# A change to a kernel

A Trainium2 kernel in raw Bass. Each change is traced through the code before it is run; then its result is given, and at the end why.

## The inputs

From the reference program:

~~~python
kernel_name = 'mk_early_fusion_d1_tok_img768_r4_8e5db4'
~~~

The reference program's inputs, by name, type and shape:

~~~text
x: float32 [2, 3, 64, 64]
txt: float32 [2, 32, 192]
L0_tok_W0: float32 [64, 48]
L0_tok_b0: float32 [64]
L0_tok_W1: float32 [64, 192]
L0_tok_b1: float32 [64]
L0_tok_W2: float32 [64, 768]
L0_tok_b2: float32 [64]
L0_tok_Wf: float32 [192, 192]
L0_tok_bf: float32 [192]
L0_tok_idx0: int32 [4096]
L0_tok_idx1: int32 [1024]
L0_tok_idx2: int32 [256]
L0_attn_qkv_w: float32 [192, 576]
L0_attn_qkv_b: float32 [576]
L0_attn_proj_w: float32 [192, 192]
L0_attn_proj_b: float32 [192]
L0_attn_fc1_w: float32 [192, 768]
L0_attn_fc1_b: float32 [768]
L0_attn_fc2_w: float32 [768, 192]
L0_attn_fc2_b: float32 [192]
L0_attn_ln1_w: float32 [192]
L0_attn_ln1_b: float32 [192]
L0_attn_ln2_w: float32 [192]
L0_attn_ln2_b: float32 [192]
L0_ffn_gate_w: float32 [32, 192]
L0_ffn_W1: float32 [32, 192, 512]
L0_ffn_b1: float32 [32, 512]
L0_ffn_W2: float32 [32, 512, 512]
L0_ffn_b2: float32 [32, 512]
L0_ffn_W3: float32 [32, 512, 64]
L0_ffn_b3: float32 [32, 64]
L0_ffn_Wl: float32 [32, 64, 192]
L0_ffn_bl: float32 [32, 192]
~~~

## The kernel

This version passes the check below. Parts that the changes do not touch are left out, as marked.

~~~python
from contextlib import ExitStack
import concourse.bass as bass
from concourse import mybir
ALU = mybir.AluOpType
ACT = mybir.ActivationFunctionType
AX_X = mybir.AxisListType.X
F32 = mybir.dt.float32
BF16 = mybir.dt.bfloat16
I32 = mybir.dt.int32
U32 = mybir.dt.uint32
NBATCH, CH, IMG = 2, 3, 64
TXT = 32
EMB = 64
D = 192
NIMG = IMG * IMG // 16
NTOK = NIMG + TXT
HEAD = 16
HID = 768
E = 32
EHID, BOT = 512, 64
LEVELS = ((1, 5, 6), (2, 3, 24), (4, 1, 96))
TC = 96
NC = NBATCH * NTOK // TC
CPB = NTOK // TC
NT = NBATCH * NTOK
DH = D // 2
HPH = D // 2 // 16
SLOTS = 128
GROUP = 32
LOAD_DMAS, LOADS = 6, 2
LANES = SLOTS // GROUP
EPS, EPS_ATTN = 1e-5, 1e-8
SCORE_BANK = (7, 7, 7, 6, 6, 4)
SHARES = ((0, 2), (2, 3), (3, 5), (5, 6))
KV_BANK, Q_BANK, KVS_BANK = (4, 5, 6, 6, 0, 5), (7, 0, 2, 3), (1, 7)
ATTEND_BANK, TURN_BANK = (4, 5, 4, 4, 5, 4), (1, 7, 1, 6, 7, 6)
MAXB = (2 * NT + E * (GROUP - 1)) // GROUP // LANES + 1
NSB = MAXB + 1
SHARED = 11584
FIRST, EARLY = 6, 10
WBUF, WBUF_2 = FIRST + LANES, 11
HALF = EHID // 2
# ... lines 43 to 45 left out
ARENA = WBUF * EXPERT_N + LANES * (EXPERT_N + EXPERT_N2)
# ... lines 47 to 49 left out
LOADED = EARLY + -(-(E - EARLY) // LOADS) * LOADS
NQ = 42
GROUPS = [(4 * g, min(4, NQ - 4 * g)) for g in range(11)]
PAIRS = [(2 * i, 0 if i < 16 else 1 if i < 20 else 2) for i in range(21)]
def dram_views(a):
    x = a["x"]
    v = {}
    v["x0"] = x.rearrange("b c y (h w) -> (y h) (b c) w", h=2)
    v["x1"] = x.rearrange("b c (p i) (h w) -> h p (b c) i w", i=2, h=4)
    v["x2"] = x.rearrange("b c (p i) (h w) -> h p (b c) i w", i=4, h=8)
    v["i0"] = a["L0_tok_idx0"].rearrange("(t p g) -> p t g", t=2, p=128)
    v["i1"] = a["L0_tok_idx1"].rearrange("(p k) -> p k", k=8)
    v["i2"] = a["L0_tok_idx2"].rearrange("(p k) -> p k", k=2)
    return v
def column(ap):
    return ap.rearrange("(n o) -> n o", o=1)
def row(ap):
    return ap.rearrange("(o n) -> o n", o=1)
def fusion_kernel(nc, a, out):
    rows = nc.dram_tensor("expert_rows", [(MAXB + 3) * SLOTS, D], F32, kind="Internal").ap()
    answers = nc.dram_tensor("expert_answers", [2 * NT + SLOTS, D], F32, kind="Internal").ap()
    dv = dram_views(a)
    out_chunks = out.rearrange("b (c p) d -> (b c) p d", p=TC)
    with ExitStack() as ctx:
        def sb(name, shape, dt=F32):
            return ctx.enter_context(nc.sbuf_tensor(name, shape, dt))
        def sem(name):
            return ctx.enter_context(nc.semaphore(name))
# ... lines 78 to 83 left out
            def carve(name, shape):
                n = 1
                for k in shape[1:]:
                    n *= k
                at[0] += n
                assert at[0] <= end, name
                v = shared[0:shape[0], at[0] - n:at[0]]
                if len(shape) == 3:
                    return v.rearrange("p (a b) -> p a b", b=shape[2])
                return v.rearrange("p (a b c) -> p a b c", b=shape[2], c=shape[3]) if len(shape) == 4 else v
# ... lines 94 to 100 left out
        bank = [ctx.enter_context(nc.psum_tensor(f"bank{i}", [128, 512], F32)) for i in range(8)]
# ... lines 102 to 170 left out
        bzT = sb("bzT", [BOT, SLOTS])
        bh1 = sb("bh1", [SLOTS, 4, 128]); bh2 = norm_room[:, 0:EHID].rearrange("s (k p) -> s k p", k=4)
        bh1T, bh2T = (an_room[:, i * EHID:(i + 1) * EHID].rearrange("p (k s) -> p k s", k=4) for i in range(2))
        eb_bf = sb("eb_bf", [3 * E, BIASES], BF16); own = sb("own", [3 * E, LANES, GROUP], BF16); own_l = sb("own_l", [3 * E, LANES, GROUP], BF16)
        b3_of = sb("b3_of", [BOT, TC])
        base = an
        slot_no = sb("slot_no", [TC, SLOTS], BF16); group_no = sb("group_no", [TC, 2, NC], BF16); in_sb = sb("in_sb", [TC, 2, NC, NSB], BF16)
        of_token = [r[0:TC, EHID + NC * SLOTS // 2:EHID + NC * SLOTS // 2 + NC * 3 * NSB // 2].bitcast(BF16).rearrange("p (c t n) -> p c t n", c=NC, t=3)
                    for r in (an_room, norm_room)]; trash = sb("trash", [SLOTS, 1])
        lo_d = sb("lo_d", [TC, NC, 2], I32); hi_d = sb("hi_d", [TC, NC, 2], I32); lo_b = sb("lo_b", [TC, NC, 2], BF16); hi_b = sb("hi_b", [TC, NC, 2], BF16)
        at_slot = [r[0:TC, EHID:EHID + NC * SLOTS // 2].bitcast(BF16).rearrange("p (c s) -> p c s", c=NC) for r in (an_room, norm_room)]
        answer_f = sb("answer_f", [SLOTS, NSB]); answer_of = sb("answer_of", [SLOTS, NSB], I32); answer_no = sb("answer_no", [SLOTS, 1], I32); last_answer_no = sb("last_answer_no", [SLOTS, 1], I32)
        picked_y = [work_w2[0:TC, c // 2, 2:4, :].rearrange("p k f -> p (k f)")[:, c % 2 * 2 * D:(c % 2 + 1) * 2 * D].rearrange(
            "p (k d) -> p k d", k=2) for c in range(NC)]
# ... lines 185 to 202 left out
        s_row = sem("slot_numbers_built"); s_hs = sem("slots_onehot_ready")
        s_sc = sem("tokens_scattered"); s_xl = sem("block_loaded"); s_xt = sem("block_turned"); s_xc = sem("block_x_ready")
        s_kl = sem("expert_loaded"); s_w1 = sem("block_w1_done"); s_h1 = [sem(f"block_h1_half_{g}") for g in range(2)]
        s_t1 = sem("block_h1_turned"); s_h1T = [sem(f"block_h1T_half_{g}") for g in range(2)]
        s_w2h = sem("block_w2_half_done"); s_w2 = sem("block_w2_done")
        s_h2 = [sem(f"block_h2_half_{g}") for g in range(2)]; s_t2 = sem("block_h2_turned")
        s_h2T = [sem(f"block_h2T_half_{g}") for g in range(2)]; s_w3 = sem("block_w3_done"); s_z = sem("block_z_copied")
        s_tz = sem("block_z_turned"); s_zT = sem("block_zT_ready"); s_wl = sem("block_wl_done"); s_by = sem("block_y_ready"); s_ys = sem("block_y_stored")
        s_zd = sem("zeros_stored"); s_yfree = sem("block_y_free"); s_b2 = sem("block_biases_done"); s_own = sem("block_owners_ready"); s_eb = sem("biases_split"); s_bl = sem("biases_loaded")
        s_w1c = sem("work_w1_copied"); s_w2a = sem("work_w2_first_half_by_act"); s_w2d = sem("work_w2_first_half_by_dve")
        s_w2b = sem("work_w2_second_half_by_dve"); s_w2e = sem("work_w2_second_half_by_act"); s_w3c = sem("work_w3_copied"); s_wlc = sem("work_wl_copied")
        s_ld = [sem("even_expert_loaded"), sem("odd_expert_loaded")]
        s_nos = sem("slot_and_group_numbers_built"); s_at = sem("answers_placed"); s_ans = sem("answer_numbers_summed"); s_ansc = sem("answer_numbers_ready"); s_ano = sem("answer_numbers_set")
# ... lines 216 to 219 left out
        block = ctx.enter_context(nc.Block())
        def slots(which, at, n, of=0):
            _, found = nc.values_load_multi_w_load_instructions(
                slot_of[0:1, of, bass.ds(at, n)], [which], min_val=0, max_val=(WBUF, WBUF_2)[of] - 1,
                skip_runtime_bounds_check_because="a load's number modulo the length of the ring, worked out by ring_slot")
            return found
        def weights_number(eng, at):
            return eng.value_load(number_of[0:1, bass.ds(at + LANES - 1, 1)], min_val=1, max_val=E)
        def await_weights(eng, number):
            eng.wait_ge(s_kl, number)
            eng.nop(nofuse=True)
        def blocks(eng):
            return eng.value_load(total[0:1, 0:1], min_val=2 * NT // SLOTS, max_val=MAXB)
        def blocks_but(eng, n):
            return eng.value_load(total[0:1, n:n + 1], min_val=2 * NT // SLOTS - n, max_val=MAXB - n)
        def chained(eng, s):
            count = [0]
            def link(ins):
                count[0] += 1
                ins.then_inc(s, 1)
                eng.wait_ge(s, count[0])
            def count_up(ins):
                count[0] += 1
                ins.then_inc(s, 1)
                return count[0]
            return link, count_up
        def load_expert(sp, e, s, s2, loaded, before_second):
            def at(name):
                return a[name][bass.ds(e, 1)]
            def into(p0, p1, at, n):
                return ring[p0:p1, s:s + 1, at:at + n]
            def into_2(p0, p1, at, n):
                return ring_2[p0:p1, s2:s2 + 1, at:at + n]
# ... lines 253 to 260 left out
        def load_answers(eng, c):
            eng.dma_start(picked_y[c], answers[0:2 * NT, :].rearrange("(k c p) d -> c p k d", k=2, c=NC)[c]).then_inc(s_pk[c], 16)
        @block.sync
        def _(sp):
# ... lines 265 to 281 left out
            def tell_loaded(k):
                sp.wait_ge(s_ld[k % 2], (k // 2 + 1) * 16 * LOAD_DMAS)
                sp.nop(nofuse=True).then_inc(s_kl, 1)
            def next_loads(k):
                _, found = nc.values_load_multi_w_load_instructions(
                    load_of[0:1, k:k + LOADS, :].rearrange("p o t -> p (o t)"), [mybir.EngineType.SP])
                return [(nc.s_assert_within(found[3 * i], 0, E - 1, skip_runtime_bounds_check_because="an expert's number, worked out as a rank among all experts"),
                         nc.s_assert_within(found[3 * i + 1], 0, E - 1),
                         nc.s_assert_within(found[3 * i + 2], 0, E - 1)) for i in range(LOADS)]
            for k in range(EARLY):
                if k == FIRST:
                    tell_loaded(k - 1)
                    sp.wait_ge(s_pr, NC)
                load_expert(sp, k, k, k, s_ld[k % 2], lambda: None)
                if k and k != FIRST:
                    tell_loaded(k - 1)
# ... lines 298 to 301 left out
            for k in range(EARLY, E):
                expert, spent, spent_2 = found[(k - EARLY) % LOADS]
                sp.wait_ge(s_w2b, spent)
                sp.nop(nofuse=True)
                sp.wait_ge(s_w2e, spent)
                sp.nop(nofuse=True)
                def wl_copied():
                    sp.wait_ge(s_wlc, spent_2)
                    sp.nop(nofuse=True)
# ... lines 311 to 326 left out
        def _(pool):
# ... lines 328 to 386 left out
            def rstd(to, variance, first, end):
                return pool.tensor_tensor(to[:, first:end], variance[:, first:end], minus_half[0:TC, first:end], ALU.pow)
# ... lines 389 to 405 left out
            def rstd_last(c):
                pool.wait_ge(s_st, NBATCH + 1 + len(SHARES) + c + 1)
                rstd(r1, var_e, c, c + 1).then_inc(s_r, 1)
# ... lines 409 to 424 left out
            def scatter_tokens(chunks):
                for c in chunks:
                    for k in range(2):
                        pool.indirect_dma_start(out=rows[:, :], out_offset=bass.IndirectOffsetOnAxis(ap=dest[:, c, k:k + 1], axis=0),
                                                in_=norm[:, c, :], in_offset=None).then_inc(s_sc, 16)
            def spread_owners(b1, at):
                pool.wait_ge(s_b2, b1)
                pool.nop(nofuse=True)
                pool.tensor_copy(own[:, :, :], owner_T[:, bass.ds(at, LANES)].unsqueeze(2).to_broadcast([3 * E, LANES, GROUP])).then_inc(s_own, 1)
            def fetch_wl(b1, at):
                found = slots(mybir.EngineType.Pool, at, LANES, 1)
                await_weights(pool, weights_number(pool, at))
                pool.wait_ge(s_w3c, b1 + 1)
                pool.nop(nofuse=True)
                pool.wait_ge(s_wl, b1)
                pool.nop(nofuse=True)
                pool.tensor_copy(own_l[:, :, :], owner_T[:, bass.ds(at, LANES)].unsqueeze(2).to_broadcast([3 * E, LANES, GROUP]))
                for j in range(LANES):
                    ins = pool.tensor_copy(work_wl[:, j, :],
                                           ring_2[0:BOT, bass.ds(found[j], 1), WL_AT:WL_AT + D].rearrange("p o f -> p (o f)"))
                ins.then_inc(s_wlc, 1)
            def set_answers(b1):
                pool.tensor_copy(answer_no[:, :], answer_of[:, bass.ds(b1, 1)]).then_inc(s_ano, 1)
            def scatter_answers(b1):
                pool.wait_ge(s_by, b1 + 1)
                pool.nop(nofuse=True)
                pool.wait_ge(s_ano, b1)
                pool.nop(nofuse=True)
                pool.indirect_dma_start(out=answers[:, :], out_offset=bass.IndirectOffsetOnAxis(ap=answer_no[:, 0:1], axis=0),
                                        in_=by[:, :], in_offset=None).then_inc(s_ys, 16)
# ... lines 455 to 460 left out
            scatter_tokens(range(NC - 2, NC))
            nb = blocks(pool)
            spread_owners(2, LANES)
            pool.wait_ge(s_xt, 2)
# ... lines 465 to 471 left out
            def free_y(stored):
                pool.wait_ge(s_ys, stored * 16)
                pool.nop(nofuse=True).then_inc(s_yfree, 1)
            most = blocks_but(pool, 1)
            with pool.Fori(1, most) as stored:
                b1 = pool.snap(stored + 1)
                at = pool.snap(b1 * LANES)
                spread_owners(pool.snap(b1 + 2), pool.snap(at + LANES))
                fetch_wl(pool.snap(b1 + 1), at)
                free_y(stored)
                set_answers(b1)
                scatter_answers(b1)
            pool.tensor_copy(last_answer_no[:, :], answer_of[:, bass.ds(nb, 1)]).then_inc(s_ano, 1)
            pool.wait_ge(s_by, nb + 1)
            pool.nop(nofuse=True)
            pool.wait_ge(s_ano, nb)
            pool.nop(nofuse=True)
            pool.indirect_dma_start(out=answers[:, :], out_offset=bass.IndirectOffsetOnAxis(ap=last_answer_no[:, 0:1], axis=0),
                                    in_=bx[:, :], in_offset=None).then_inc(s_ys, 16)
            pool.wait_ge(s_ys, nb * 16)
            pool.nop(nofuse=True)
        @block.vector
        def _(dve):
# ... lines 495 to 514 left out
            def ring_slot(to, number, wbuf, lap):
                link(dve.tensor_scalar(lap[:, 0, :], number, wbuf + 0.5, 1.0 / wbuf, ALU.is_gt, ALU.add))
                for m in range(2):
                    link(dve.scalar_tensor_tensor(out=lap[:, m + 1, :], in0=number, scalar=(m + 2) * wbuf + 0.5, in1=lap[:, m, :],
                                                  op0=ALU.is_gt, op1=ALU.add))
                link(dve.scalar_tensor_tensor(out=to, in0=lap[:, 2, :], scalar=-float(wbuf), in1=number, op0=ALU.mult, op1=ALU.add))
# ... lines 521 to 541 left out
            def normalise(dst, src, scale, c):
                return dve.tensor_scalar(dst[:, c, :], src[:, c, :], mv[:, c, 0:1], scale[:, c:c + 1],
                                         ALU.subtract, ALU.mult)
            def variance(to, eps, first, end):
                return dve.tensor_scalar(to[:, first:end], mv[:, first:end, 1], eps, None, ALU.add)
# ... lines 547 to 568 left out
            def elu_q(i):
                dve.wait_ge(s_qe, i + 1)
                link(dve.tensor_scalar(qe[:, i % 2, :], qe[:, i % 2, :], 1.0, None, ALU.min))
                b, m = i // 2, i % 2
                dve.scalar_tensor_tensor(out=qT[:, m, b * NTOK:(b + 1) * NTOK], in0=bank[Q_BANK[i]][0:DH, 0:NTOK], scalar=0.0,
                                         in1=qe[:, i % 2, :], op0=ALU.max, op1=ALU.add).then_inc(s_qc, 1)
            def elu_k(c):
                dve.wait_ge(s_ke, c + 1)
                link(dve.tensor_scalar(ke[:, c % 2, :], ke[:, c % 2, :], 1.0, None, ALU.min))
                dve.scalar_tensor_tensor(out=kt[:, c, :], in0=bank[KV_BANK[c]][0:TC, 0:D], scalar=0.0,
                                         in1=ke[:, c % 2, :], op0=ALU.max, op1=ALU.add).then_inc(s_kc, 1)
            def mask_kv(b):
                dve.wait_ge(s_kvs, b + 1)
                g = slice(2 * b, 2 * b + 2)
                kvp = bank[KVS_BANK[b]][0:DH, 0:2 * (DH + 1)].rearrange("p (g n) -> p g n", g=2)
                dve.tensor_tensor(kvx[:, g, 0:DH], kvp[:, :, 0:DH], heads[:, :].unsqueeze(1).to_broadcast([DH, 2, DH]), ALU.mult).then_inc(s_kvc, 1)
                link(dve.tensor_copy(ksum[:, g], kvp[:, :, DH]))
                one_column = heads[:, :].rearrange("p (h d) -> p h d", d=HEAD)[:, :, 0]
                dve.tensor_tensor(kvx[:, g, DH:DH + HPH], one_column.unsqueeze(1).to_broadcast([DH, 2, HPH]),
                                  ksum[:, g].unsqueeze(2).to_broadcast([DH, 2, HPH]), ALU.mult).then_inc(s_kvc, 1)
            def attended(c):
                return bank[ATTEND_BANK[c]][0:TC, 0:2 * (DH + HPH)].rearrange("p (m n) -> p m n", m=2)
# ... lines 591 to 600 left out
            def add_attention(c):
                dve.wait_ge(s_pr, c + 1)
                dve.tensor_tensor(x2t[:, c, :], bank[2 + c % 2][0:TC, 0:D], an[:, c, :], ALU.add).then_inc(s_x2r, 1)
                dve.wait_ge(s_x2r, c + 1)
                return count_up(dve.bn_stats(stats[:, c, :], x2t[:, c, :]))
            def measure(c, done):
                dve.wait_ge(s_dc, done)
                link(dve.bn_aggr(mv[:, c, :], stats[:, c, :]))
                for first, end in SHARES:
                    if end == c + 1:
                        variance(var_e, EPS_ATTN, first, end).then_inc(s_st, 1)
            def normalise_x2(c):
                dve.wait_ge(s_r, NBATCH + 2 + [c < end for _, end in SHARES].index(True))
                normalise(norm, x2t, r2, c).then_inc(s_n, 1)
# ... lines 615 to 648 left out
            def normalise_h3(c):
                dve.wait_ge(s_r, NBATCH + 1 + len(SHARES) + c + 1)
                normalise(norm, h3, r1, c).then_inc(s_n, 1)
# ... lines 652 to 664 left out
            def scores(c):
                return bank[SCORE_BANK[c]][0:TC, c * E:(c + 1) * E]
            def two_best(c0, c1):
                for c in range(c0, c1):
                    dve.wait_ge(s_lg, c + 1)
                    last = dve.max(top[:, c, :], scores(c))
                link(last)
                for c in range(c0, c1):
                    last = dve.max_index(topi[:, c, :], top[:, c, :], scores(c))
                link(last)
            def select(c0, c1):
                for k in range(2):
                    last = dve.tensor_tensor(oneh[:, k, c0:c1, :], iota_slot[0:TC, 0:E].unsqueeze(1).to_broadcast([TC, c1 - c0, E]),
                                             topi[:, c0:c1, k:k + 1].to_broadcast([TC, c1 - c0, E]), ALU.is_equal)
                link(last)
                return dve.tensor_tensor(sel[:, c0:c1, :], oneh[:, 0, c0:c1, :], oneh[:, 1, c0:c1, :], ALU.add)
# ... lines 681 to 711 left out
            link(last)
            with nc.allow_low_precision(reason="whole numbers below 256 are exact in bf16"):
                dve.tensor_reduce(fact[:, :], facts[:, :, :], AX_X, ALU.add).then_inc(s_fact, 1)
            link(dve.tensor_scalar(past[:, :], upto[:, 0, :], part[0:TC, 0:1], None, ALU.is_gt))
# ... lines 716 to 741 left out
            def find_slots(i):
                at = slice(i * SLOTS, (i + 1) * SLOTS)
                for c in range(NC):
                    last = dve.tensor_scalar(hot_slot[:, c, at], slot_row[:, at], dest_f[:, c, 0:1], None, ALU.is_equal)
                link(last)
                for c in range(NC):
                    dve.scalar_tensor_tensor(out=hot_slot[:, c, at], in0=slot_row[:, at], scalar=dest_f[:, c, 1:2], in1=hot_slot[:, c, at],
                                             op0=ALU.is_equal, op1=ALU.add).then_inc(s_hs, 1)
            find_slots(0)
            find_slots(1)
            def copy_turned(dst, src, done):
                for g in range(2):
                    dve.tensor_copy(dst[:, 2 * g:2 * g + 2, :],
                                    src[:, g * 2 * SLOTS:(g + 1) * 2 * SLOTS].rearrange("p (k s) -> p k s", k=2)).then_inc(done[g], 1)
            def copy_h1(b1):
                dve.wait_ge(s_t1, b1)
                dve.nop(nofuse=True)
                copy_turned(bh1T, bank[2], s_h1T)
            def copy_h2(b1):
                dve.wait_ge(s_t2, b1)
                dve.nop(nofuse=True)
                copy_turned(bh2T, bank[3], s_h2T)
            def copy_w2(found, g, j):
                return dve.tensor_copy(work_w2[:, j, 2 * g:2 * g + 2, :].rearrange("p k f -> p (k f)"),
                                       ring[:, bass.ds(found[j], 1), W2_AT + g * 1024:W2_AT + (g + 1) * 1024].rearrange("p o f -> p (o f)"))
            def fetch_w2(found, b1, g, done):
                if b1 is not None:
                    dve.wait_ge((s_w2h, s_w2)[g], b1)
                    dve.nop(nofuse=True)
                for j in range(LANES - 1):
                    ins = copy_w2(found, g, j)
                ins.then_inc(done, 1)
            def fetch_w3(found):
                for j in range(LANES):
                    ins = dve.tensor_copy(work_w3[:, j, :, :].rearrange("p k f -> p (k f)"),
                                          ring_2[:, bass.ds(found[j], 1), W3_AT:W3_AT + 4 * BOT].rearrange("p o f -> p (o f)"))
                ins.then_inc(s_w3c, 1)
            def copy_z(b1):
                dve.wait_ge(s_w3, b1 + 1)
                dve.nop(nofuse=True)
                dve.tensor_copy(bz[:, :], bank[5][:, 0:BOT]).then_inc(s_z, 1)
            def copy_zT(b1, at):
                dve.wait_ge(s_tz, b1)
                dve.nop(nofuse=True)
                dve.tensor_tensor(bzT[0:BOT, :].rearrange("p (j s) -> p j s", j=LANES),
                                  bank[7][0:BOT, 0:SLOTS].rearrange("p (j s) -> p j s", j=LANES),
                                  b3_of[:, bass.ds(at, LANES)].unsqueeze(2).to_broadcast([BOT, LANES, GROUP]), ALU.add).then_inc(s_zT, 1)
            dve.nop(nofuse=True).then_inc(s_w3c, 1)
            dve.nop(nofuse=True).then_inc(s_w2b, 1)
            found = slots(mybir.EngineType.DVE, 0, 2 * LANES)
            await_weights(dve, weights_number(dve, 0))
            fetch_w2(found, None, 0, s_w2d)
            copy_h1(1)
            fetch_w2(found, None, 1, s_w2b)
            dve.wait_ge(s_b3, 1)
            dve.tensor_copy(b3_of[:, :], bank[5][0:BOT, 0:TC])
            ring_slot(slot_of[0:1, 1, 0:TC], bank[6][0:1, NUMBER * TC:(NUMBER + 1) * TC], WBUF_2, lap_2)
            dve.nop(nofuse=True).then_inc(s_slot2, 1)
            dve.wait_ge(s_xt, 2)
            fetch_w3(slots(mybir.EngineType.DVE, 0, LANES, 1))
            dve.tensor_scalar(lo_d[:, :, :], dest[:, :, :], SLOTS - 1, None, ALU.bitwise_and)
            link(dve.tensor_scalar(hi_d[:, :, :], dest[:, :, :], SLOTS.bit_length() - 1, None, ALU.logical_shift_right))
            dve.tensor_copy(lo_b[:, :, :], lo_d[:, :, :])
            link(dve.tensor_copy(hi_b[:, :, :], hi_d[:, :, :]))
            dve.wait_ge(s_nos, 3)
            for k in range(2):
                last = dve.tensor_tensor(in_sb[:, k, :, :], slot_no[:, 0:NSB].unsqueeze(1).to_broadcast([TC, NC, NSB]),
                                         hi_b[:, :, k:k + 1].to_broadcast([TC, NC, NSB]), ALU.is_equal)
            link(last)
            def find_answers(k):
                dve.tensor_scalar(of_token[k][:, :, 0, :], in_sb[:, k, :, :], part[0:TC, 0:1], None, ALU.mult)
                dve.tensor_tensor(of_token[k][:, :, 1, :], in_sb[:, k, :, :], group_no[:, k, :].unsqueeze(2).to_broadcast([TC, NC, NSB]), ALU.mult)
                dve.tensor_copy(of_token[k][:, :, 2, :], in_sb[:, k, :, :])
                dve.tensor_tensor(at_slot[k], slot_no[:, :].unsqueeze(1).to_broadcast([TC, NC, SLOTS]),
                                  lo_b[:, :, k:k + 1].to_broadcast([TC, NC, SLOTS]), ALU.is_equal).then_inc(s_at, 1)
            find_answers(0)
            await_weights(dve, weights_number(dve, LANES))
            fetch_w2(found[LANES:], 1, 0, s_w2d)
            fetch_w2(found[LANES:], 1, 1, s_w2b)
            dve.wait_ge(s_ans, 1)
            copy_h2(1)
            copy_h1(2)
            dve.wait_ge(s_sc, 16 * 2 * NC)
            find_answers(1)
            found = slots(mybir.EngineType.DVE, 2 * LANES, LANES)
            dve.wait_ge(s_ans, 2)
            summed = bank[7][:, 0:3 * NSB].rearrange("s (t n) -> s t n", t=3)
            link(dve.tensor_copy(answer_f[:, :], summed[:, 0, :]))
            link(dve.scalar_tensor_tensor(out=answer_f[:, :], in0=summed[:, 1, :], scalar=float(TC), in1=answer_f[:, :], op0=ALU.mult, op1=ALU.add))
            link(dve.scalar_tensor_tensor(out=answer_f[:, :], in0=summed[:, 2, :], scalar=trash[:, 0:1], in1=answer_f[:, :], op0=ALU.mult, op1=ALU.subtract))
            link(dve.tensor_scalar(answer_f[:, :], answer_f[:, :], trash[:, 0:1], None, ALU.subtract))
            dve.tensor_scalar(answer_of[:, :], answer_f[:, :], -1.0, None, ALU.mult).then_inc(s_ansc, 1)
            copy_z(1)
            dve.wait_ge(s_ex, 1)
            link(dve.tensor_reduce(sm[:, :], sc[:, :, 0:E], AX_X, ALU.add))
            link(dve.reciprocal(sm[:, :], sm[:, :]))
            link(dve.tensor_tensor(tw[:, :, :], sc[:, :, E:], sm[:, :].unsqueeze(2).to_broadcast([TC, NC, 2]), ALU.mult))
            link(dve.tensor_tensor(tws[:, :], tw[:, :, 0], tw[:, :, 1], ALU.add))
            link(dve.tensor_scalar(tws[:, :], tws[:, :], 1e-20, None, ALU.add))
            link(dve.reciprocal(tws[:, :], tws[:, :]))
            dve.tensor_tensor(tw[:, :, :], tw[:, :, :], tws[:, :].unsqueeze(2).to_broadcast([TC, NC, 2]), ALU.mult)
            fetch_w3(slots(mybir.EngineType.DVE, LANES, LANES, 1))
            copy_zT(1, 0)
            await_weights(dve, weights_number(dve, 2 * LANES))
            fetch_w2(found, 2, 0, s_w2d)
            fetch_w2(found, 2, 1, s_w2b)
            nb, most = blocks(dve), blocks_but(dve, 1)
            with dve.Fori(1, nb - 2) as b:
                b1 = dve.snap(b + 1)
                after = dve.snap(b + 2)
                at = dve.snap(b1 * LANES)
                found = slots(mybir.EngineType.DVE, at + LANES, LANES)
                found_2 = slots(mybir.EngineType.DVE, at, LANES, 1)
                number = weights_number(dve, at + LANES)
                copy_h2(b1)
                copy_h1(after)
                copy_z(b1)
                fetch_w3(found_2)
                copy_zT(b1, dve.snap(b * LANES))
                await_weights(dve, number)
                fetch_w2(found, after, 0, s_w2d)
                fetch_w2(found, after, 1, s_w2b)
            found_2 = slots(mybir.EngineType.DVE, dve.snap(most * LANES), LANES, 1)
            copy_h2(most)
            copy_h1(nb)
            copy_z(most)
            fetch_w3(found_2)
            copy_zT(most, dve.snap(most * LANES - LANES))
            copy_h2(nb)
            copy_z(nb)
            copy_zT(nb, dve.snap(most * LANES))
            for c in range(NC):
                dve.wait_ge(s_pk[c], 16)
                link(dve.scalar_tensor_tensor(out=norm[:, c, :], in0=picked_y[c][:, 0, :], scalar=tw[:, c, 0:1],
                                              in1=h3[:, c, :], op0=ALU.mult, op1=ALU.add))
                dve.scalar_tensor_tensor(out=an[:, c, :], in0=picked_y[c][:, 1, :], scalar=tw[:, c, 1:2],
                                         in1=norm[:, c, :], op0=ALU.mult, op1=ALU.add).then_inc(s_fin, 1)
        @block.scalar
        def _(act):
# ... lines 881 to 931 left out
            def scale_turned(first, b, banks, k_lnw):
                for k in range(2):
                    act.wait_ge(s_nT, first + 2 * b + k + 1)
                    act.activation(xT[0:DH, k, b * NTOK:(b + 1) * NTOK], bank[banks[k]][0:DH, 0:NTOK], ACT.Identity,
                                   scale=lnw[:, k_lnw, k:k + 1], bias=lnw[:, k_lnw + 1, k:k + 1]).then_inc(s_xT, 1)
            def exp_q(i):
                act.wait_ge(s_q, i + 1)
                if i >= 2:
                    act.wait_ge(s_qc, i - 1)
                act.activation(qe[:, i % 2, :], bank[Q_BANK[i]][0:DH, 0:NTOK], ACT.Exp).then_inc(s_qe, 1)
            def exp_k(c):
                act.wait_ge(s_kv, c + 1)
                if c >= 2:
                    act.wait_ge(s_kc, c - 1)
                act.activation(ke[:, c % 2, :], bank[KV_BANK[c]][0:TC, 0:D], ACT.Exp).then_inc(s_vc, 1)
                act.copy(vt[:, c, :, 0:DH], bank[KV_BANK[c]][0:TC, D:2 * D].rearrange("p (m e) -> p m e", m=2)).then_inc(s_ke, 1)
            def copy_turned_out(c):
                act.wait_ge(s_oT, c + 1)
                act.copy(oT[0:DH, :, c * TC:(c + 1) * TC],
                         bank[TURN_BANK[c]][0:DH, 0:2 * TC].rearrange("p (m t) -> p m t", m=2)).then_inc(s_oTc, 1)
            def gelu_mlp(b, f):
                act.wait_ge(s_f1, 6 * b + f + 1)
                act.activation(h1T[:, f, b * NTOK:(b + 1) * NTOK], bank[4 * b + f % 2][:, 0:NTOK], ACT.Gelu,
                               bias=fc1_b[:, f:f + 1]).then_inc(s_f1c, 1)
# ... lines 956 to 990 left out
            def load_block(b1):
                act.dma_start(bx[:, :], rows[bass.ds(b1 * SLOTS, SLOTS), :]).then_inc(s_xl, 16)
            def copy_x(b1, x_at):
                act.wait_ge(s_xt, b1)
                act.nop(nofuse=True)
                act.copy(bxT[:, 0, :], x_at[:, 0:SLOTS])
                for g in range(2):
                    ins = act.copy(bxT[g * EMB:(g + 1) * EMB, 1 + g, :], x_at[0:EMB, SLOTS:2 * SLOTS])
                ins.then_inc(s_xc, 1)
            def copy_x_and_load(b1):
                copy_x(b1, bank[4])
                load_block(b1 + 1)
            def gelu_1(b1):
                act.wait_ge(s_w1, b1)
                act.nop(nofuse=True)
                for g in range(2):
                    act.activation(bh1[:, 2 * g:2 * g + 2, :], bank[0][:, :].rearrange("s (p k) -> s k p", k=4)[:, 2 * g:2 * g + 2, :],
                                   ACT.Gelu).then_inc(s_h1[g], 1)
            def gelu_2(b1):
                act.wait_ge(s_w2, b1)
                act.nop(nofuse=True)
                for g in range(2):
                    act.activation(bh2[:, 2 * g:2 * g + 2, :], bank[1][:, :].rearrange("s (p k) -> s k p", k=4)[:, 2 * g:2 * g + 2, :],
                                   ACT.Gelu).then_inc(s_h2[g], 1)
            def copy_w1(found, j):
                return act.copy(work_w1[:, j, :], ring[:, bass.ds(found[j], 1), W1_AT:W2_AT].rearrange("p o f -> p (o f)"))
            def copy_w2_last(found, b1):
                if b1 is not None:
                    act.wait_ge(s_w2h, b1)
                    act.nop(nofuse=True)
                j = LANES - 1
                act.copy(work_w2[:, j, 0:2, :].rearrange("p k f -> p (k f)"),
                         ring[:, bass.ds(found[j], 1), W2_AT:W2_AT + 1024].rearrange("p o f -> p (o f)")).then_inc(s_w2a, 1)
            def fetch_w2_second(found):
                j = LANES - 1
                act.copy(work_w2[:, j, 2:4, :].rearrange("p k f -> p (k f)"),
                         ring[:, bass.ds(found, 1), W2_AT + 1024:W2_AT + 2048].rearrange("p o f -> p (o f)")).then_inc(s_w2e, 1)
            def copy_y(b1):
                act.wait_ge(s_wl, b1 + 1)
                act.nop(nofuse=True)
                act.wait_ge(s_yfree, b1)
                act.nop(nofuse=True)
                act.copy(by[:, :], bank[6][0:SLOTS, 0:D]).then_inc(s_by, 1)
            act.nop(nofuse=True).then_inc(s_by, 1)
            act.nop(nofuse=True).then_inc(s_w2e, 1)
            found = slots(mybir.EngineType.Activation, 0, LANES)
            await_weights(act, weights_number(act, 0))
            for j in range(LANES):
                ins = copy_w1(found, j)
            ins.then_inc(s_w1c, 1)
            copy_x(1, bank[4])
            copy_w2_last(found, None)
            fetch_w2_second(found[LANES - 1])
            gelu_1(1)
            found = slots(mybir.EngineType.Activation, LANES, LANES)
            await_weights(act, weights_number(act, LANES))
            for j in range(LANES):
                ins = copy_w1(found, j)
            ins.then_inc(s_w1c, 1)
            copy_x(2, bank[7])
            act.wait_ge(s_sc, 16 * 2 * NC)
            act.dma_start(bx[:, :], rows[3 * SLOTS:4 * SLOTS, :]).then_inc(s_xl, 16)
            copy_w2_last(found, 1)
            def fetch_w1(b1, at, y_of):
                found = slots(mybir.EngineType.Activation, at - 1, LANES + 1)
                number = weights_number(act, at)
                gelu_2(b1)
                fetch_w2_second(found[0])
                gelu_1(act.snap(b1 + 1))
                copy_y(y_of)
                await_weights(act, number)
                copy_w1(found[1:], 0)
                copy_x_and_load(act.snap(b1 + 2))
                for j in range(1, LANES):
                    ins = copy_w1(found[1:], j)
                ins.then_inc(s_w1c, 1)
                copy_w2_last(found[1:], act.snap(b1 + 1))
            nb, most, last_but_two = blocks(act), blocks_but(act, 1), blocks_but(act, 2)
            gelu_2(1)
            fetch_w2_second(found[LANES - 1])
            gelu_1(2)
            found = slots(mybir.EngineType.Activation, 2 * LANES, LANES)
            await_weights(act, weights_number(act, 2 * LANES))
            copy_w1(found, 0)
            copy_x_and_load(3)
            for j in range(1, LANES):
                ins = copy_w1(found, j)
            ins.then_inc(s_w1c, 1)
            copy_w2_last(found, 2)
            with act.Fori(1, last_but_two) as before_b1:
                fetch_w1(act.snap(before_b1 + 1), act.snap(before_b1 * LANES + 2 * LANES), before_b1)
            found = slots(mybir.EngineType.Activation, act.snap(most * LANES + LANES - 1), 1)
            gelu_2(most)
            fetch_w2_second(found[0])
            gelu_1(nb)
            copy_y(last_but_two)
            gelu_2(nb)
            copy_y(most)
            act.wait_ge(s_wl, nb + 1)
            act.nop(nofuse=True)
            act.wait_ge(s_xl, most * 16)
            act.nop(nofuse=True)
            act.copy(bx[:, :], bank[6][0:SLOTS, 0:D]).then_inc(s_by, 1)
            act.wait_ge(s_ys, nb * 16)
            act.nop(nofuse=True)
            for c in range(1, NC, 2):
                load_answers(act, c)
            act.wait_ge(s_xl, most * 16)
            act.nop(nofuse=True)
        @block.tensor
        def _(pe):
            pe.wait_ge(s_hi, 1)
            pe.wait_ge(s_id, 3)
            def keep_warm(n, free):
                for _ in range(n):
                    pe.matmul(bank[free][:, 0:128], ident[:, :], ident[:, :], start=True, stop=True)
            def spread(g):
                q, n = GROUPS[g]
                if g >= 2:
                    pe.wait_ge(s_hot, g - 1)
                for k in range(n):
                    ins = pe.matmul(bank[4 + g % 2][:, k * 128:(k + 1) * 128], hi_bf[:, q + k:q + k + 1].to_broadcast([128, 128]),
                                    ident_bf[:, :], start=True, stop=True)
                ins.then_inc(s_bc, 1)
            def gather(g):
# ... lines 1116 to 1197 left out
            def turn_normed(first, b, banks):
                pe.wait_ge(s_n, first + CPB * (b + 1))
                for k in range(2):
                    for t in range(CPB):
                        ins = pe.transpose(bank[banks[k]][0:DH, t * TC:(t + 1) * TC],
                                           norm[:, b * CPB + t, k * DH:(k + 1) * DH], ident[0:TC, 0:TC])
                    ins.then_inc(s_nT, 1)
            def queries(b):
                for m in range(2):
                    for k in range(2):
                        r = DH + k
                        ins = pe.matmul(bank[Q_BANK[2 * b + m]][0:DH, 0:NTOK], qkv_w[0:r, k, m * DH:(m + 1) * DH],
                                        xT[0:r, k, b * NTOK:(b + 1) * NTOK], start=(k == 0), stop=(k == 1))
                    ins.then_inc(s_q, 1)
            def keys_values(c):
                for k in range(2):
                    r = DH + k
                    ins = pe.matmul(bank[KV_BANK[c]][0:TC, 0:2 * D], xT[0:r, k, c * TC:(c + 1) * TC], qkv_w[0:r, k, D:3 * D],
                                    start=(k == 0), stop=(k == 1))
                ins.then_inc(s_kv, 1)
            def sum_kv(b):
                pe.wait_ge(s_kc, CPB * (b + 1))
                for m in range(2):
                    for t in range(CPB):
                        c = b * CPB + t
                        ins = pe.matmul(bank[KVS_BANK[b]][0:DH, m * (DH + 1):(m + 1) * (DH + 1)],
                                        kt[:, c, m * DH:(m + 1) * DH], vt[:, c, m, :], start=(t == 0), stop=(t == CPB - 1))
                ins.then_inc(s_kvs, 1)
            def attend(c):
                for m in range(2):
                    ins = pe.matmul(bank[ATTEND_BANK[c]][0:TC, m * (DH + HPH):(m + 1) * (DH + HPH)],
                                    qT[:, m, c * TC:(c + 1) * TC], kvx[:, c // CPB * 2 + m, :], start=True, stop=True)
                ins.then_inc(s_o, 1)
            def turn_out(c):
                pe.wait_ge(s_oc, c + 1)
                for m in range(2):
                    ins = pe.transpose(bank[TURN_BANK[c]][0:DH, m * TC:(m + 1) * TC], ot[:, c % 2, m * DH:(m + 1) * DH],
                                       ident[0:TC, 0:TC])
                ins.then_inc(s_oT, 1)
            def project(c):
                pe.wait_ge(s_oTc, c + 1)
                if c >= 2:
                    pe.wait_ge(s_x2r, c - 1)
                for m in range(2):
                    r = DH + m
                    ins = pe.matmul(bank[2 + c % 2][0:TC, 0:D], oT[0:r, m, c * TC:(c + 1) * TC], proj_w[0:r, m, :],
                                    start=(m == 0), stop=(m == 1))
                ins.then_inc(s_pr, 1)
            def mlp_in(b, f):
                if f >= 2:
                    pe.wait_ge(s_f1c, 6 * b + f - 1)
                for k in range(2):
                    ins = pe.matmul(bank[4 * b + f % 2][:, 0:NTOK], fc1_w[:, k, f * 128:(f + 1) * 128],
                                    xT[0:DH, k, b * NTOK:(b + 1) * NTOK], start=(k == 0), stop=(k == 1))
                ins.then_inc(s_f1, 1)
            def mlp_out(c):
                pe.wait_ge(s_f1c, 6 * (c // CPB + 1))
                if c >= 2:
                    pe.wait_ge(s_h3, c - 1)
                for f in range(6):
                    ins = pe.matmul(bank[2 + c % 2][0:TC, 0:D], h1T[:, f, c * TC:(c + 1) * TC], fc2_w[:, f, :],
                                    start=(f == 0), stop=(f == 5))
                ins.then_inc(s_f2, 1)
            def turn_last(c):
                pe.wait_ge(s_n, 2 * NC + c + 1)
                if c >= 2:
                    pe.wait_ge(s_xT3, c - 1)
                for k in range(2):
                    ins = pe.transpose(bank[c % 2][0:DH, k * TC:(k + 1) * TC], norm[:, c, k * DH:(k + 1) * DH], ident[0:TC, 0:TC])
                ins.then_inc(s_nT, 1)
            def score(c):
                pe.wait_ge(s_xT3, c + 1)
                for k in range(2):
                    ins = pe.matmul(bank[SCORE_BANK[c]][0:TC, c * E:(c + 1) * E], xT[0:DH, k, c * TC:(c + 1) * TC], gateT[:, k, :],
                                    start=(k == 0), stop=(k == 1))
                ins.then_inc(s_lg, 1)
# ... lines 1274 to 1353 left out
            def rows_of(x, k):
                return x[:, k * 128:min(D, (k + 1) * 128)]
            def gather_columns(i, k, to):
                for c in range(NC):
                    if k == 0:
                        pe.wait_ge(s_hs, i * NC + c + 1)
                    ins = pe.matmul(to[0:(128, EMB)[k], k * SLOTS:(k + 1) * SLOTS], rows_of(norm[:, c, :], k),
                                    hot_slot[:, c, i * SLOTS:(i + 1) * SLOTS], start=(c == 0), stop=(c == NC - 1))
                return ins
            def turn_block(loads):
                pe.wait_ge(s_xl, loads * 16)
                pe.nop(nofuse=True)
                for k in range(2):
                    ins = pe.transpose(bank[4][0:(128, EMB)[k], k * SLOTS:(k + 1) * SLOTS], rows_of(bx[:, :], k), ident[:, :])
                ins.then_inc(s_xt, 1)
            def lane(j):
                return slice(j * GROUP, (j + 1) * GROUP)
            def w1_block(b1):
                pe.wait_ge(s_own, b1)
                pe.nop(nofuse=True)
                pe.matmul(bank[0][:, :], own[:, :, :].rearrange("p j s -> p (j s)"), eb_bf[:, B1_AT:BL_AT], start=True, stop=False)
                pe.wait_ge(s_w1c, b1)
                pe.nop(nofuse=True)
                pe.wait_ge(s_xc, b1)
                pe.nop(nofuse=True)
                for j in range(LANES):
                    pe.matmul(bank[0][lane(j), :], bxT[:, 0, lane(j)], work_w1[:, j, 0:EHID], start=False, stop=False)
                for g in range(2):
                    for j in range(LANES):
                        ins = pe.matmul(bank[0][lane(j), g * HALF:(g + 1) * HALF], bxT[:, 1 + g, lane(j)], work_w1[:, j, EHID:], start=False, stop=(g == 1))
                ins.then_inc(s_w1, 1)
            def turn_hidden(b1, hidden, ready, to, done):
                for k in range(4):
                    if k % 2 == 0:
                        pe.wait_ge(ready[k // 2], b1)
                        pe.nop(nofuse=True)
                    ins = pe.transpose(to[:, k * SLOTS:(k + 1) * SLOTS], hidden[:, k, :], ident[:, :])
                ins.then_inc(done, 1)
            def w2_half(b1, g):
                pe.wait_ge(s_h1T[g], b1)
                pe.nop(nofuse=True)
                if g == 0:
                    pe.wait_ge(s_w2a, b1)
                    pe.nop(nofuse=True)
                    pe.wait_ge(s_w2d, b1)
                    pe.nop(nofuse=True)
                else:
                    pe.wait_ge(s_w2b, b1 + 1)
                    pe.nop(nofuse=True)
                    pe.wait_ge(s_w2e, b1 + 1)
                    pe.nop(nofuse=True)
                for k in (2 * g, 2 * g + 1):
                    for j in range(LANES):
                        ins = pe.matmul(bank[1][lane(j), :], bh1T[:, k, lane(j)], work_w2[:, j, k, :], start=False, stop=(k == 3))
                ins.then_inc((s_w2h, s_w2)[g], 1)
            def add_b2(b1):
                pe.wait_ge(s_own, b1)
                pe.nop(nofuse=True)
                pe.matmul(bank[1][:, :], own[:, :, :].rearrange("p j s -> p (j s)"), eb_bf[:, 0:EHID], start=True, stop=False).then_inc(s_b2, 1)
            def w3_block(b1):
                pe.wait_ge(s_w3c, b1 + 1)
                pe.nop(nofuse=True)
                for k in range(4):
                    if k % 2 == 0:
                        pe.wait_ge(s_h2T[k // 2], b1)
                        pe.nop(nofuse=True)
                    for j in range(LANES):
                        ins = pe.matmul(bank[5][lane(j), 0:BOT], bh2T[:, k, lane(j)], work_w3[:, j, k, :], start=(k == 0), stop=(k == 3))
                ins.then_inc(s_w3, 1)
            def turn_z(b1):
                pe.wait_ge(s_z, b1)
                pe.nop(nofuse=True)
                pe.transpose(bank[7][0:BOT, 0:SLOTS], bz[:, :], ident[:, :]).then_inc(s_tz, 1)
            def wl_block(b1):
                pe.wait_ge(s_wlc, b1 + 1)
                pe.nop(nofuse=True)
                pe.wait_ge(s_zT, b1)
                pe.nop(nofuse=True)
                pe.wait_ge(s_by, b1)
                pe.nop(nofuse=True)
                pe.matmul(bank[6][:, 0:D], own_l[:, :, :].rearrange("p j s -> p (j s)"), eb_bf[:, BL_AT:], start=True, stop=False)
                for j in range(LANES):
                    ins = pe.matmul(bank[6][lane(j), 0:D], bzT[:, lane(j)], work_wl[:, j, :], start=False, stop=True)
                ins.then_inc(s_wl, 1)
            pe.nop(nofuse=True).then_inc(s_wl, 1)
            pe.nop(nofuse=True).then_inc(s_w3, 1)
            pe.nop(nofuse=True).then_inc(s_b2, 1)
            pe.wait_ge(s_eb, 1)
            keep_warm(12, 3)
            pe.wait_ge(s_own_c, 1)
            pe.matmul(bank[5][0:BOT, 0:TC], eb_bf[:, B3_AT:B1_AT], owner_T[:, :], start=True, stop=True).then_inc(s_b3, 1)
            gather_columns(0, 0, bank[4])
            gather_columns(0, 1, bank[4]).then_inc(s_xt, 1)
            pe.wait_ge(s_sched, 1)
            nb = blocks(pe)
            w1_block(1)
            gather_columns(1, 0, bank[7])
            turn_hidden(1, bh1, s_h1, bank[2], s_t1)
            gather_columns(1, 1, bank[7]).then_inc(s_xt, 1)
            add_b2(1)
            w2_half(1, 0)
            w2_half(1, 1)
            def sum_answers(k):
                pe.wait_ge(s_at, k + 1)
                for c in range(NC):
                    ins = pe.matmul(bank[7][:, 0:3 * NSB], at_slot[k][:, c, :], of_token[k][:, c, :, :].rearrange("p w n -> p (w n)"),
                                    start=(k == 0 and c == 0), stop=(k == 1 and c == NC - 1))
                ins.then_inc(s_ans, 1)
            def to_next_block(b1, after, between):
                w1_block(after)
                turn_hidden(b1, bh2, s_h2, bank[3], s_t2)
                turn_block(b1)
                turn_hidden(after, bh1, s_h1, bank[2], s_t1)
                w3_block(b1)
                between()
                add_b2(after)
                w2_half(after, 0)
                turn_z(b1)
                w2_half(after, 1)
                wl_block(b1)
            pe.wait_ge(s_xc, 2)
            sum_answers(0)
            to_next_block(1, 2, lambda: sum_answers(1))
            with pe.Fori(2, nb) as b1:
                to_next_block(b1, pe.snap(b1 + 1), lambda: None)
            turn_hidden(nb, bh2, s_h2, bank[3], s_t2)
            w3_block(nb)
            turn_z(nb)
            wl_block(nb)
_INS = (["x", "txt"] + [f"L0_tok_{n}" for n in ("W0", "b0", "W1", "b1", "W2", "b2", "Wf", "bf", "idx0", "idx1", "idx2")]
        + [f"L0_attn_{n}" for n in ("qkv_w", "qkv_b", "proj_w", "proj_b", "fc1_w", "fc1_b", "fc2_w", "fc2_b",
                                    "ln1_w", "ln1_b", "ln2_w", "ln2_b")]
        + [f"L0_ffn_{n}" for n in ("gate_w", "W1", "b1", "W2", "b2", "W3", "b3", "Wl", "bl")])
def kernel(**inputs):
    import numpy as _np
    import concourse.bacc as _bacc
    from concourse import mybir as _mybir
    from concourse.bass_utils import run_bass_kernel_spmd as _run
    nc = _bacc.Bacc("TRN2", target_bir_lowering=False, num_devices=1)
    arrays, args = {}, {}
    for name in _INS:
        a = _np.ascontiguousarray(inputs[name])
        arrays[f"in_{name}_dram"] = a
        args[name] = nc.dram_tensor(f"in_{name}_dram", a.shape, _mybir.dt.from_np(a.dtype), kind="ExternalInput").ap()
    out = nc.dram_tensor("out_0_dram", (NBATCH, NTOK, D), F32, kind="ExternalOutput").ap()
    fusion_kernel(nc, args, out)
    r = _run(nc, [arrays], core_ids=[0])
    return r.results[0]["out_0_dram"]
~~~

## The check

Each version is built for the chip and then run in the instruction-level simulator with its race detector on. The run must end, and the outputs must be finite and agree with the reference within bounds. A version can fail by a data race, a semaphore race, a deadlock, NaN or inf, wrong values, a read of memory that it has not written, or a refusal by the build. The simulator fills memory that was never written with NaN and refuses most reads of bytes that still belong to an earlier tile.

## Change 1, to the kernel above

~~~diff
--- before.py
+++ after.py
@@ -817,21 +817,22 @@
             find_answers(0)
             await_weights(dve, weights_number(dve, LANES))
             fetch_w2(found[LANES:], 1, 0, s_w2d)
-            fetch_w2(found[LANES:], 1, 1, s_w2b)
             dve.wait_ge(s_ans, 1)
             copy_h2(1)
             copy_h1(2)
+            fetch_w2(found[LANES:], 1, 1, s_w2b)
+            copy_z(1)
             dve.wait_ge(s_sc, 16 * 2 * NC)
             find_answers(1)
+            fetch_w3(slots(mybir.EngineType.DVE, LANES, LANES, 1))
             found = slots(mybir.EngineType.DVE, 2 * LANES, LANES)
             dve.wait_ge(s_ans, 2)
-            summed = bank[7][:, 0:3 * NSB].rearrange("s (t n) -> s t n", t=3)
+            summed = bank[6][:, 0:3 * NSB].rearrange("s (t n) -> s t n", t=3)
             link(dve.tensor_copy(answer_f[:, :], summed[:, 0, :]))
             link(dve.scalar_tensor_tensor(out=answer_f[:, :], in0=summed[:, 1, :], scalar=float(TC), in1=answer_f[:, :], op0=ALU.mult, op1=ALU.add))
             link(dve.scalar_tensor_tensor(out=answer_f[:, :], in0=summed[:, 2, :], scalar=trash[:, 0:1], in1=answer_f[:, :], op0=ALU.mult, op1=ALU.subtract))
             link(dve.tensor_scalar(answer_f[:, :], answer_f[:, :], trash[:, 0:1], None, ALU.subtract))
             dve.tensor_scalar(answer_of[:, :], answer_f[:, :], -1.0, None, ALU.mult).then_inc(s_ansc, 1)
-            copy_z(1)
             dve.wait_ge(s_ex, 1)
             link(dve.tensor_reduce(sm[:, :], sc[:, :, 0:E], AX_X, ALU.add))
             link(dve.reciprocal(sm[:, :], sm[:, :]))
@@ -840,7 +841,6 @@
             link(dve.tensor_scalar(tws[:, :], tws[:, :], 1e-20, None, ALU.add))
             link(dve.reciprocal(tws[:, :], tws[:, :]))
             dve.tensor_tensor(tw[:, :, :], tw[:, :, :], tws[:, :].unsqueeze(2).to_broadcast([TC, NC, 2]), ALU.mult)
-            fetch_w3(slots(mybir.EngineType.DVE, LANES, LANES, 1))
             copy_zT(1, 0)
             await_weights(dve, weights_number(dve, 2 * LANES))
             fetch_w2(found, 2, 0, s_w2d)
@@ -1048,9 +1048,11 @@
                 ins = copy_w1(found, j)
             ins.then_inc(s_w1c, 1)
             copy_x(2, bank[7])
+            copy_w2_last(found, 1)
             act.wait_ge(s_sc, 16 * 2 * NC)
             act.dma_start(bx[:, :], rows[3 * SLOTS:4 * SLOTS, :]).then_inc(s_xl, 16)
-            copy_w2_last(found, 1)
+            gelu_2(1)
+            fetch_w2_second(found[LANES - 1])
             def fetch_w1(b1, at, y_of):
                 found = slots(mybir.EngineType.Activation, at - 1, LANES + 1)
                 number = weights_number(act, at)
@@ -1065,18 +1067,15 @@
                     ins = copy_w1(found[1:], j)
                 ins.then_inc(s_w1c, 1)
                 copy_w2_last(found[1:], act.snap(b1 + 1))
-            nb, most, last_but_two = blocks(act), blocks_but(act, 1), blocks_but(act, 2)
-            gelu_2(1)
-            fetch_w2_second(found[LANES - 1])
             gelu_1(2)
             found = slots(mybir.EngineType.Activation, 2 * LANES, LANES)
             await_weights(act, weights_number(act, 2 * LANES))
-            copy_w1(found, 0)
-            copy_x_and_load(3)
-            for j in range(1, LANES):
+            for j in range(LANES):
                 ins = copy_w1(found, j)
             ins.then_inc(s_w1c, 1)
             copy_w2_last(found, 2)
+            copy_x_and_load(3)
+            nb, most, last_but_two = blocks(act), blocks_but(act, 1), blocks_but(act, 2)
             with act.Fori(1, last_but_two) as before_b1:
                 fetch_w1(act.snap(before_b1 + 1), act.snap(before_b1 * LANES + 2 * LANES), before_b1)
             found = slots(mybir.EngineType.Activation, act.snap(most * LANES + LANES - 1), 1)
@@ -1456,26 +1455,44 @@
             def sum_answers(k):
                 pe.wait_ge(s_at, k + 1)
                 for c in range(NC):
-                    ins = pe.matmul(bank[7][:, 0:3 * NSB], at_slot[k][:, c, :], of_token[k][:, c, :, :].rearrange("p w n -> p (w n)"),
+                    ins = pe.matmul(bank[6][:, 0:3 * NSB], at_slot[k][:, c, :], of_token[k][:, c, :, :].rearrange("p w n -> p (w n)"),
                                     start=(k == 0 and c == 0), stop=(k == 1 and c == NC - 1))
                 ins.then_inc(s_ans, 1)
-            def to_next_block(b1, after, between):
+            def to_next_block(b1, after):
                 w1_block(after)
                 turn_hidden(b1, bh2, s_h2, bank[3], s_t2)
                 turn_block(b1)
                 turn_hidden(after, bh1, s_h1, bank[2], s_t1)
                 w3_block(b1)
-                between()
                 add_b2(after)
                 w2_half(after, 0)
                 turn_z(b1)
                 w2_half(after, 1)
                 wl_block(b1)
-            pe.wait_ge(s_xc, 2)
+            w1_block(2)
             sum_answers(0)
-            to_next_block(1, 2, lambda: sum_answers(1))
-            with pe.Fori(2, nb) as b1:
-                to_next_block(b1, pe.snap(b1 + 1), lambda: None)
+            turn_hidden(1, bh2, s_h2, bank[3], s_t2)
+            turn_hidden(2, bh1, s_h1, bank[2], s_t1)
+            w3_block(1)
+            add_b2(2)
+            w2_half(2, 0)
+            turn_block(1)
+            turn_z(1)
+            w2_half(2, 1)
+            sum_answers(1)
+            w1_block(3)
+            turn_hidden(2, bh2, s_h2, bank[3], s_t2)
+            wl_block(1)
+            turn_block(2)
+            turn_hidden(3, bh1, s_h1, bank[2], s_t1)
+            w3_block(2)
+            add_b2(3)
+            w2_half(3, 0)
+            turn_z(2)
+            w2_half(3, 1)
+            wl_block(2)
+            with pe.Fori(3, nb) as b1:
+                to_next_block(b1, pe.snap(b1 + 1))
             turn_hidden(nb, bh2, s_h2, bank[3], s_t2)
             w3_block(nb)
             turn_z(nb)
~~~

### Trace

1. Hunks in order.
- DVE prologue: `fetch_w2(found[LANES:], 1, 1, s_w2b)` moves behind `copy_h1(2)`; `copy_z(1)` and the block-2 `fetch_w3` move up around `find_answers(1)`; `summed` is read from bank 6 instead of bank 7.
- ACT prologue: `copy_w2_last(found, 1)` moves before the `s_sc` wait; `gelu_2(1)` and `fetch_w2_second` move up; `copy_x_and_load(3)` moves behind all four `copy_w1` and `copy_w2_last(found, 2)`; the `blocks` loads move down.
- PE: `sum_answers` writes bank 6; `between` goes; the trips for blocks 1 and 2 are written out with `wl_block(1)` delayed past `w1_block(3)`; the `Fori` starts at 3.

2. Bank 6, earlier users. Before `sum_answers(0)`, the last printed reader is `ring_slot(... bank[6][0:1, NUMBER * TC:...])`. Each of its operations goes through `link`, so DVE has waited for it before `find_answers(0)` increments `s_at` to 1, and `sum_answers(0)` waits for that. Any ACT reader in the left-out lines is earlier in ACT's queue than `copy_x(2, bank[7])`, whose `s_xc` = 2 is awaited by `w1_block(2)`; the Trainium skill's PSUM page calls ScalarE's queue strict FIFO. Width 3*NSB is 54 columns, inside the bank.

3. Does the accumulation survive between the two sums? Only (k=0, c=0) has `start=True`. Between the sums PE writes banks 3, 2, 5, 1, 4, 7, 1. The other writer of bank 6, `wl_block(1)`, comes after `sum_answers(1)` and after `w1_block(3)`. A start clears PSUM accumulation bits per bank and quadrant, as the PSUM page states, so those starts leave bank 6 alone.

4. Can `wl_block(1)` overwrite bank 6 while DVE still reads `summed`? It waits `s_zT` ≥ 1. DVE's `copy_zT(1, 0)` follows the three reads of `summed`, and all three are linked. The reads are complete before `s_zT` reaches 1.

5. Bank 7. `turn_z(1)` now precedes the reading of the sums, but those are no longer there. Bank 7's last reader is `copy_x(2, bank[7])`, covered by `s_xc` ≥ 2 in `w1_block(2)`, which now replaces the removed `pe.wait_ge(s_xc, 2)`. `turn_z(2)` follows `wl_block(1)`, which waited for `copy_zT(1)`, the reader of the previous content.

6. Aliases. `bh2T` is `an_room` columns 512 to 1024; `at_slot[0]` starts at 512 and runs to 896, with `of_token[0]` behind it. `copy_h2(1)` overwrites them, and `dve.wait_ge(s_ans, 1)` still stands in front. `bh2` is `norm_room` 0 to 512, which holds tokens that the scatters read: `gelu_2(1)` still follows ACT's `s_sc` wait, and its `s_w2` ≥ 1 follows the PE gathers. `at_slot[1]` and `of_token[1]` begin at 512 in `norm_room`, clear of `bh2`; `find_answers(1)` keeps its `s_sc` wait.

7. Work buffers on DVE. The moved `fetch_w2(.., 1, 1)` waits `s_w2` ≥ 1 and brings `s_w2b` to 3 (nop, first fetch, this one); `w2_half(2, 1)` wants 3. The moved `fetch_w3` overwrites `work_w3`, last read by `w3_block(1)`; `copy_z(1)` just before waits `s_w3` ≥ 2, which is that block. Its weights were awaited by `weights_number(dve, LANES)`. `s_w3c` becomes 3, as `w3_block(2)` needs.

8. ACT in its new order. `copy_w2_last(found, 1)` waits `s_w2h` ≥ 1, giving `s_w2a` 2. The DMA into `bx` gives `s_xl` 16. `gelu_2(1)` waits `s_w2` ≥ 1, so the second-half copy of lane 3 is safe; `s_w2e` becomes 3, and `found` is still block 2's. `gelu_1(2)` waits `s_w1` ≥ 2, so `work_w1` and `bxT` are free. `copy_w1` brings `s_w1c` to 3. `copy_w2_last(found, 2)` waits `s_w2h` ≥ 2. `copy_x(3)` waits `s_xt` ≥ 3 (two gathers, `turn_block(1)`), then `load_block(4)` overwrites `bx` only after its turn.

9. Is there a cycle among PE, ACT and DVE through the first trip? PE: `w1_block(2)` needs `s_own` 2, `s_w1c` 2, `s_xc` 2, none of which needs later PE work. `sum_answers(0)` lets DVE reach `copy_h2(1)`. `turn_hidden(1, bh2)` needs `gelu_2(1)`, available after `w2_half(1, 1)`. `turn_hidden(2, bh1)` needs `gelu_1(2)`. `w3_block(1)` needs `copy_h2(1)`. `w2_half(2, 0)` needs `copy_h1(2)`, `s_w2a` 2, `s_w2d` 2. `turn_block(1)` needs `s_xl` 16. `turn_z(1)` needs `copy_z(1)`, now ahead of `find_answers(1)`. `sum_answers(1)` needs `s_at` 2, for which DVE needs nothing beyond `s_w3` 2 and `s_sc`. Every one is reachable.

10. Second written-out trip. `w1_block(3)` needs `s_w1c` 3 and `s_xc` 3: ACT gets both once `w2_half(2, 0)` and `turn_block(1)` are done. `turn_hidden(2, bh2)` needs `s_h2` 2, from `fetch_w1(2)` in ACT's first loop trip, where `gelu_2` waits `s_w2` ≥ 2, already met. `wl_block(1)` makes `s_wl` 2, releasing `copy_y(1)`, which comes after `gelu_1(3)`. `turn_block(2)` needs `s_xl` 32 from `load_block(4)`, and bank 4 was released by `s_xc` 3. `w2_half(3, 0)` wants `s_w2a` 3 and `s_w2d` 3; `w2_half(3, 1)` wants `s_w2b` 4 and `s_w2e` 4 (fetched in `fetch_w1(2)`). `wl_block(2)` wants `s_by` 2, from `copy_y(1)`. All meet.

11. The remaining input of `w1_block(3)` is `s_own` 3, on Pool. It must not sit behind a `fetch_wl(2, LANES)`, which waits `s_wl` ≥ 2, now later than `w1_block(3)`. The Pool loop does `spread_owners(b1 + 2, ..)` before `fetch_wl(b1 + 1, ..)`; the first trip has block 4's owners and block 3's `fetch_wl`, so block 3's spread lies in left-out lines 465 to 471. Its place there cannot be read. The loop's order, if kept there, needs only `s_b2` 3, from `add_b2(2)`, which precedes `w1_block(3)`. It stays the open point.

12. Loads. If each loaded expert has at least one group, block 3 uses at most the twelfth expert (index 11), whose slots depend on block 1's copies and `fetch_wl(1)`, which wants `s_wl` 1 (the nop). For block 4, index 15 can need `fetch_wl(2)`, thus `wl_block(1)`; ACT awaits block 4 only after `copy_y(1)`, and PE reaches `wl_block(1)` without it. Under that condition no circle appears.

13. Loop end. nb is at least 9. `Fori(3, nb)` runs b1 = 3 to nb-1 with `w1_block(4)` to `w1_block(nb)`; a middle trip such as 6 is the unchanged body. The tail is unchanged, and each `wl_block` number occurs once in order.

14. Forecast: it should pass. The riskiest new access is `wl_block(1)` writing bank 6 over the summed answers, closed by `pe.wait_ge(s_zT, b1)` behind the linked reads. The remaining risk is a deadlock from the unseen Pool prologue; a race on an unseen reader of bank 6 ranks below it.

Verdict before the run: it passes the check (chance of passing: 85 in 100).

### Result

The version passed the check. It also gave the right result on a Trainium2 chip.

## Why change 1 passed

A near version failed with a data race:

~~~text
RaceCondition: Single-core race (core 0)
WRITE(norm_room) without proper synchronization with prior op READ(norm_room) that updates tokens_scattered to 32, but this WRITE only waited on tokens_scattered >= 0. The prior op is SDMA packets on SWDGE queue 0 (qPoolDynamic) engines 0,1,2,3,4,5,6,7,8,9,10,11,12,13,14,15 (#52 on engine 0).
Prior Instruction I-1639 :  PL DMACopy out=[dt.float32@expert_rows_set:[[192, 2560], [1, 192]]] in=[dt.float32@norm_room_set:[[1152, 96], [1, 192]], dt.int32@dest_set+1:[[12, 96], [1, 1]], R[Pool_last_index_1637]] queue=qPoolDynamic mode=Copy oob_is_err=True cce_op=AluOpType.bypass single_packet=False ant_dge_precooked=False  update:S[tokens_scattered]+=16
[cut]
~~~

From that version to this one:

~~~diff
--- before.py
+++ after.py
@@ -1050,8 +1050,8 @@
             copy_x(2, bank[7])
             copy_w2_last(found, 1)
+            act.wait_ge(s_sc, 16 * 2 * NC)
+            act.dma_start(bx[:, :], rows[3 * SLOTS:4 * SLOTS, :]).then_inc(s_xl, 16)
             gelu_2(1)
             fetch_w2_second(found[LANES - 1])
-            act.wait_ge(s_sc, 16 * 2 * NC)
-            act.dma_start(bx[:, :], rows[3 * SLOTS:4 * SLOTS, :]).then_inc(s_xl, 16)
             def fetch_w1(b1, at, y_of):
                 found = slots(mybir.EngineType.Activation, at - 1, LANES + 1)
~~~

The likeliest place to break is the early `gelu_2(1)`. It writes `bh2`, which is `norm_room[:, 0:EHID]`, columns 0 to 511. `scatter_tokens` sends `norm[:, c, :]` from the same room to DRAM, and chunks 0, 1 and 2 (192 columns each) reach into those columns. The only completion signal of those DMA reads is `tokens_scattered`, raised by 16 for each of 2 × 6 transfers.

What keeps it right is `act.wait_ge(s_sc, 16 * 2 * NC)`, a wait for 192 that stands on ACT's queue before `gelu_2(1)`. The wait for `s_w2` inside `gelu_2` orders the PE gathers of `norm`, not the DMA reads.

The near version placed `gelu_2(1)` before that wait. Its message names a write to `norm_room` that had waited for `tokens_scattered >= 0`, against the transfer that brings it to 32. The printed source starts at chunk 0 and uses `dest_set+1`, so it is `c = 0`, `k = 1`. The writer is not named; it is likely the first activation of `gelu_2(1)`, on columns 0 to 255. Moving the wait and the load ahead of `gelu_2(1)` is the only difference between the two versions.

The rule comes from the code's aliasing and the message. The Trainium skill's DMA page adds that only the full semaphore count shows a DMA is finished. The near version on a chip: not run.

The trace in hindsight. The forecast was right. Step 6 decided it: it found that `bh2` shares `norm_room` with the tokens the scatters read, and closed it with ACT's `s_sc` wait. That is the fault the near version met.

No step's conclusion is demonstrably false. Step 6 is loose in one number: `at_slot[1]` begins at column 512 of `norm_room`, but `of_token[1]` begins at 896; both are clear of `bh2`, as the step says.

At least two steps rested on left-out lines. Step 11 said so for block 3's `spread_owners`. Step 10 ended "All meet" without the wait of `copy_y(1)` for `s_yfree` ≥ 1. The Pool loop's `free_y(1)` stands behind `fetch_wl(3, ..)`, which waits for `s_wl` ≥ 3, hence for `wl_block(2)`. The first increment of `s_yfree` must therefore lie in unprinted lines. The pass settles both doubts in the simulator, and the right chip result agrees.

To carry over. When an activation is moved earlier on its queue and writes a buffer that shares memory with the source of an asynchronous DMA, check that the wait for the DMA's full semaphore count still stands before it, on its own queue or behind a signal it waits for; a wait on the matmuls that read the same memory does not cover the DMA if PE has not waited for that DMA.
